# A change to a kernel

A Trainium2 kernel in raw Bass. Each change is traced through the code before it is run; then its result is given, and at the end why.

## The inputs

From the reference program:

~~~python
kernel_name = 'mk_adaln_d1_jaxref_r4_5ee368'
~~~

The reference program's inputs, by name, type and shape:

~~~text
L0_attn_x: float32 [4, 512, 512]
L0_attn_wq: float32 [512, 3072]
L0_attn_wkv_a: float32 [512, 192]
L0_attn_wkv_b: float32 [128, 4096]
L0_attn_wo: float32 [2048, 512]
L0_ffn_wa: float32 [512, 16]
L0_ffn_rg: float32 [16, 512, 256]
L0_ffn_rgb: float32 [16, 256]
L0_ffn_rw1: float32 [16, 512, 256]
L0_ffn_rb1: float32 [16, 256]
L0_ffn_rw2: float32 [16, 256, 512]
L0_ffn_rb2: float32 [16, 512]
L0_ffn_sg: float32 [2, 512, 256]
L0_ffn_sgb: float32 [2, 256]
L0_ffn_sw1: float32 [2, 512, 256]
L0_ffn_sb1: float32 [2, 256]
L0_ffn_sw2: float32 [2, 256, 512]
L0_ffn_sb2: float32 [2, 512]
L0_c: float32 [4, 512]
L0_wmod: float32 [512, 3072]
~~~

## The kernel

This version passes the check below. Parts that the changes do not touch are left out, as marked.

~~~python
from contextlib import ExitStack
import numpy as np
import concourse.bass as bass
from concourse import mybir
ALU = mybir.AluOpType
ACT = mybir.ActivationFunctionType
AX = mybir.AxisListType
F32 = mybir.dt.float32
F32R = mybir.dt.float32r
BF16 = mybir.dt.bfloat16
I32 = mybir.dt.int32
U32 = mybir.dt.uint32
# ... lines 13 to 37 left out
        self.n += 1
        self.eng.wait_ge(self.sem, self.base + self.n)
class Kernel:
    def __init__(self, nc, ctx, ins, out):
        self.nc, self.ctx, self.out = nc, ctx, out
        self.ins = ins
        self.sems = []
        d = lambda name, shape, dt: nc.dram_tensor(name, shape, dt, kind="Internal").ap()
        self.mod_d = d("mod_d", [B, VECS * D], F32)
        self.wqk_d = d("wqk_d", [H, P, 2, DC, P], F32)
        self.hT_d = d("hT_d", [B, P, DC, 2, S], F32)
        self.cT_d = d("cT_d", [B, P, 2, S], F32)
        self.kpe_d = d("kpe_d", [B, P, 2, S], F32)
        self.c_d = d("c_d", [B, P, TB, 2, P], F32)
        self.qpe_d = d("qpe_d", [B, H * HALF // P, P, P // HALF, S], F32)
        self.mhl_d = d("mhl_d", [H // 2, P, 2, 2, D], F32)
        self.w1s_d = d("w1s_d", [NE, P, DC, 2, 2 * F], F32)
        self.w2s_d = d("w2s_d", [NE, P, FC, 2, D], F32)
        self.base_d = d("base_d", [B, TB, P, D], F32)
        self.sum_d = d("sum_d", [B, TB, P, D], F32)
        self.h2_d = d("h2_d", [B * S, D], F32)
        self.h2T_d = d("h2T_d", [P, DC, 2, S], F32)
        self.y_d = d("y_d", [NBLK * PB, D], F32)
        self.ident = self.sb("ident", [P, P], F32)
    def sb(self, name, shape, dt, ctx=None):
        return (ctx or self.ctx).enter_context(self.nc.sbuf_tensor(name, shape, dt))
    def ps(self, name, shape, dt, ctx):
        return ctx.enter_context(self.nc.psum_tensor(name, shape, dt))
# ... lines 66 to 75 stand in the diff
    for n, (sh, sl, mh, ml) in enumerate(pairs):
        nc.tensor.matmul(out, sh, mh, start=n == 0, stop=False)
        nc.tensor.matmul(out, sh, ml, start=False, stop=False)
        last = nc.tensor.matmul(out, sl, mh, start=False, stop=n == len(pairs) - 1)
    return last
class Front:
    def __init__(self, K, ctx):
        sb = lambda n, s, d: K.sb(n, s, d, ctx)
        self.x0 = sb("f_x0", [P, TB, D], F32)
        self.mask = sb("f_mask", [P, S], BF16)
        self.st = sb("f_st", [P, TB, 6], F32)
        self.mv = sb("f_mv", [P, TB, 2], F32)
        self.ve = sb("f_ve", [P, TB], F32)
        self.rs = sb("f_rs", [P, TB], F32)
        self.half = sb("f_half", [P, TB], F32)
        self.csT = sb("f_csT", [P, DC, B], F32)
        self.x_in, self.t_in = [K.sem("p_x_in0"), K.sem("p_x_in1")], K.sem("p_t_in")
        self.pch, self.dch, self.step_v = K.sem("p_pch"), K.sem("p_dch"), K.sem("p_step_v")
        self.var_ok, self.rstd_ok, self.x_n = K.sem("p_var_ok"), K.sem("p_rstd_ok"), K.sem("p_x_n")
    def stats(self, nc, dve, b, x, seen):
        ch = Chain(dve, self.dch, b * (2 * TB))
        dve.wait_ge(self.x_in[seen[0]], seen[1])
        for t in range(TB):
            ch.n += 1
            nc.vector.bn_stats(self.st[:, t], x[:, t]).then_inc(ch.sem, 1)
        dve.wait_ge(ch.sem, ch.base + ch.n)
        dve.sem_inc(self.step_v, 1)
        for t in range(TB):
# ... lines 104 to 129 left out
        self.K = K
# ... lines 131 to 166 left out
def stage_front(K, N, X, A, W, modcol):
# ... lines 168 to 174 left out
    assert NG == TB == DC == 4 and ROPE + ROPE == P and 1 + FEW * (NG + 1) == H
# ... lines 176 to 180 left out
    with ExitStack() as ctx:
# ... lines 182 to 195 left out
        tab = N.rows
# ... lines 197 to 228 left out
        def sync(sp, late):
# ... lines 230 to 282 left out
            sp.dma_start(N.rows[:, :, :], K.ins["c_rope"].rearrange("a p n -> p a n")).then_inc(t_in, 16)
# ... lines 284 to 349 left out
        def scalar(act):
# ... lines 351 to 386 left out
            for u in range(2):
                act.sem_inc(out_h[u], 16)
                act.sem_inc(out_q[u], 16)
            act.sem_inc(out_k, KST)
            act.sem_inc(out_c, 16)
# ... lines 392 to 436 left out
        def vector(dve):
# ... lines 438 to 458 left out
            def mod_row(v):
# ... lines 460 to 469 left out
                dve.sem_inc(mod_ok, 1)
# ... lines 471 to 495 left out
            dve.sem_inc(q_rd, 2)
            for credit in (r_lo, k_rd, rot):
                dve.sem_inc(credit, 1)
# ... lines 499 to 664 left out
class SecondNorm:
    def __init__(self, K, ctx):
        self.K = K
# ... lines 668 to 672 left out
        self.rows = sb("n_rows", [P, 4, D], F32)
# ... lines 674 to 679 left out
    def sems(self, pre):
# ... lines 681 to 685 left out
    def prepare(self, pool):
        nc, ins = self.K.nc, self.K.ins["L0_ffn_sb2"]
        self.chain = Chain(pool, self.pch)
        self.cleared()
# ... lines 690 to 694 left out
    def cleared(self):
        for i in range(TB):
            self.K.nc.gpsimd.memset(self.acc[:, i], 0.0).then_inc(self.acc_used, 1)
    def load(self, pool, b):
        K = self.K
        pool.dma_start(self.x[:, :, :], K.ins["L0_attn_x"][b].rearrange("(t p) n -> p t n", p=P)).then_inc(self.loaded, 16)
        pool.dma_start(self.rows[:, :, :].rearrange("p v n -> p (v n)"),
                       K.mod_d[b:b + 1, 2 * D:6 * D].broadcast_to([P, 4 * D])).then_inc(self.loaded, 16)
    def steps(self, pool, b):
        K, nc, tt = self.K, self.K.nc, self.K.nc.gpsimd.tensor_tensor
# ... lines 705 to 716 left out
        row = lambda v: lambda i: self.rows[:, v:v + 1].broadcast_to([P, 1, D])
        tile_of = lambda src: lambda i: src[:, i:i + 1]
        tiles(t, self.acc, row(0), ALU.mult, ch.sem)
        self.cleared()
# ... lines 721 to 734 left out
    def last_share(self, dve, i):
        if i == 0:
            dve.wait_ge(self.loaded, 16 * SH + 32 * B)
        self.K.nc.vector.tensor_tensor(self.acc[:, i], self.acc[:, i], self.rows[:, 0], ALU.mult)
    def last_sums(self, dve, freed):
# ... lines 740 to 742 left out
        dve.sem_inc(freed, 1)
    def last_stats(self, i):
        self.K.nc.vector.bn_stats(self.st[:, i], self.x[:, i]).then_inc(self.dch, 1)
    def last_var(self, dve):
        dve.wait_ge(self.dch, 2 * TB)
        dve.sem_inc(self.step, 1)
# ... lines 749 to 760 left out
    def last_modulated(self, dve, h, v, op, n, done=None):
        for i in range(TB):
            dve.wait_ge(self.dch, n * TB + i + 1)
            ins = self.K.nc.vector.tensor_tensor(h[:, i], h[:, i], self.rows[:, v], op).then_inc(self.dch, 1)
        if done is not None:
            dve.wait_ge(self.dch, (n + 2) * TB)
            dve.sem_inc(done, 1)
# ... lines 768 to 776 left out
    def stats(self, dve, n):
        nc = self.K.nc
        dve.wait_ge(self.dch, n * (2 * TB) + TB)
        dve.sem_inc(self.step, 1)
# ... lines 781 to 784 left out
def stage_attention(K, N, X, A, front, rotated, mask_z):
# ... lines 786 to 792 left out
    with ExitStack() as ctx:
# ... lines 794 to 831 left out
        N.sems("a_")
# ... lines 833 to 877 left out
        with nc.Block() as block:
            @block.sync
            def _(sp):
# ... lines 881 to 920 left out
                            raw(u, e + v, (q + 2) % 4, False)
                def four(m, early, phase, ends=False):
                    for v in range(2):
                        for u in range(2):
                            head(m * 4 + v * 2 + u, m, v, u, min(early + v, 4), phase, not (ends and v))
                def load_wm():
                    for u in range(2):
                        sp.dma_start(wm[:, u], K.ins["L0_wmod"].rearrange("(c p) (v n) -> v p c n", p=P, n=D)[4 + u]
                                     ).then_inc(wm_in[u], 16)
                front_sync(sp, load_wm)
                sp.wait_ge(qp, 1)
                load_w(2, 0)
                last_rows(sp)
                A.stored(sp)
                for v in range(2):
                    load_m(v, v)
                four(0, 0, 0)
                four(1, 2, 0)
                with sp.Fori(2, DBL[0] - 1) as m:
                    four(m, 4, 0)
                four(DBL[0] - 1, 4, 0)
                for m in range(*DBL):
                    four(m, 4, 1)
                with sp.Fori(DBL[1], B * H // 4 - 1) as m:
                    four(m, 4, 2)
                sp.wait_ge(ws_out[1], 32 * (EARLY // 2 + EXTRA + 1))
                sp.dma_start(hT[:, 0].rearrange("p c s n -> p (c s n)").bitcast(F32),
                             K.w1s_d[E].rearrange("p c s n -> p (c s n)")).then_inc(K.shared_in, 16)
# ... lines 949 to 954 stand in the diff
                    s = b % 2
                    pool.dma_start(hT[:, s].rearrange("p c s n -> p (c s n)").bitcast(F32),
                                   K.hT_d[b].rearrange("p c s n -> p (c s n)")).then_inc(h_in[s], 16)
                    pool.dma_start(cT[:, s].rearrange("p s n -> p (s n)").bitcast(F32),
                                   K.cT_d[b].rearrange("p s n -> p (s n)")).then_inc(b_in[s], 16)
                    pool.dma_start(kpe[:, s].rearrange("p s n -> p (s n)").bitcast(F32),
                                   K.kpe_d[b].rearrange("p s n -> p (s n)")).then_inc(b_in[s], 16)
                def load_c(b):
                    pool.dma_start(cv[:, :, :, :].rearrange("p t s n -> p (t s n)").bitcast(F32),
                                   K.c_d[b].rearrange("p t s n -> p (t s n)")).then_inc(c_in, 16)
                def signs():
                    ch, m = Chain(pool, mod_ch), mrow[:, 1]
                    pool.wait_ge(mod_ev, 2)
                    ch.after(nc.gpsimd.tensor_scalar(msgn, m, 0.0, 2.0, ALU.is_ge, ALU.mult))
                    ch.after(nc.gpsimd.tensor_scalar(msgn, msgn, -1.0, None, ALU.add))
                    ch.after(nc.gpsimd.tensor_tensor(m, m, msgn, ALU.mult))
                    ch.after(nc.gpsimd.tensor_scalar(m, m, 0.25, None, ALU.max))
                    ch.after(nc.gpsimd.tensor_tensor(m, m, msgn, ALU.mult))
                    pool.dma_start(K.mod_d[:, 4 * D:6 * D], mrow[:, :, :].rearrange("b v n -> b (v n)")).then_inc(mod_out, 16)
                front_gpsimd(pool)
                N.prepare(pool)
                signs()
                pool.wait_ge(pv, 2)
                pool.wait_ge(mod_out, 16)
                N.load(pool, 0)
                pool.wait_ge(pv, 3)
                A.stored(pool)
                load(1)
                pool.wait_ge(h_in[1], 16)
                pool.sem_inc(landed_h, 1)
                pool.wait_ge(b_in[1], 32)
                pool.sem_inc(landed, 1)
                for b in range(1, B):
                    pool.wait_ge(pv, H * b)
                    load_c(b)
                    if b + 1 < B:
                        pool.wait_ge(qp, H * b)
                        pool.wait_ge(sc, 4 * H * b)
                        load(b + 1)
                    pool.wait_ge(c_in, 16 * b)
                    pool.sem_inc(landed_c, 1)
                    pool.wait_ge(ac, b * (PAIRS * TB) + TB)
                    pool.wait_ge(N.loaded, 16 * SH + 32 * b)
                    N.steps(pool, b - 1)
                    pool.dma_start(K.base_d[b - 1].rearrange("t p n -> p t n"), N.x[:, :, :]).then_inc(N.base_out, 16)
                    if b + 1 < B:
                        pool.wait_ge(h_in[(b + 1) % 2], 16 * (b // 2 + 1))
                        pool.sem_inc(landed_h, 1)
                        pool.wait_ge(b_in[(b + 1) % 2], 32 * (b // 2 + 1))
                        pool.sem_inc(landed, 1)
                    pool.wait_ge(N.base_out, 16 * b)
                    pool.wait_ge(N.h2_out, 16 * b)
# ... lines 1007 to 1012 stand in the diff
                    for i in range(TB):
                        act.wait_ge(mx, g * 4 + i + 1)
                        nc.scalar.activation(pr[i], pr[i], ACT.Exp, bias=nmax[:, i:i + 1], scale=-1.0,
                                             accum_out=rsum[:, i:i + 1]).then_inc(ex, 1)
                def shares(g):
                    act.wait_ge(rc, g + 1)
                    for i in range(TB):
                        nc.scalar.activation(pr[i], pr[i], ACT.Copy, scale=rinv[:, i:i + 1]).then_inc(nr, 1)
                def q_high(g):
                    act.wait_ge(qp, g + 1)
                    nc.scalar.activation(qT[:, 0], psX[:, :], ACT.Copy, scale=SCALE).then_inc(q_hi, 1)
                def o_high(n, half, bank=psY[:, :]):
                    act.wait_ge(pv, n * 2 + half + 1)
                    nc.scalar.activation(oT[:, :, 0, HALF_[half][0]], two_of(bank), ACT.Copy).then_inc(o_hi, 1)
                def p_high(g, u):
                    for k, (src, dst, _) in enumerate(groups):
                        act.wait_ge(pt, g * 3 + k + 1)
                        nc.scalar.activation(pT[:, u, 0, dst], src, ACT.Copy).then_inc(p_hi, 1)
                def split_high(b, i):
                    act.wait_ge(raw_in[b], (i // 2) * 48 + 48)
                    act.wait_ge(ws_out[b], (i // 2) * 32 + 32)
                    nc.scalar.activation(ws[:, b, 0], rw[:, b], ACT.Copy).then_inc(sp_hi, 1)
                def pair(n, v, early, last, phase, _):
                    for u in range(2):
                        g = n * 2 + u
                        todo = chunks(g, u, phase)
                        exps(g)
                        if not u and early:
                            if early == 1:
                                A.stored(act)
                            o_high(n - 1, 0)
                        split_high(*todo[0])
                        shares(g)
                        if not (last and u):
                            q_high(g + 1)
                        for c in todo[1:]:
                            split_high(*c)
                        if not u and early:
                            o_high(n - 1, 1)
                        p_high(g, u)
                front_scalar(act)
                for b in range(2):
                    act.sem_inc(ws_out[b], 32)
                q_high(0)
                last_query(act)
# ... lines 1058 to 1063 stand in the diff
                front_vector(dve)
                for landed_ in (landed_h, landed, landed_c):
                    dve.sem_inc(landed_, 1)
                dve.sem_inc(o_lo, 1)
                dve.sem_inc(ac, TB)
                dve.wait_ge(mask_z, 2)
                def softmax(g, between):
                    for i in range(TB):
                        dve.wait_ge(sc, g * 4 + max(i + 1, 2))
                        dve.sem_inc(step_d, 1)
                        w = (i + 1) * P
                        nc.vector.tensor_tensor_reduce(out=pr[i], in0=score[i][:, 0:w], in1=mask[:, S - w:S], scale=-1.0,
                                                       scalar=3e38, op0=ALU.add, op1=ALU.min,
                                                       accum_out=nmax[:, i:i + 1]).then_inc(mx, 1)
                    between()
                    dve.wait_ge(ex, g * 4 + 4)
                    nc.vector.reciprocal(rinv, rsum).then_inc(rc, 1)
                def mod_row(u):
                    dve.wait_ge(mod_mm, u + 1)
                    if u:
                        nc.vector.tensor_copy(mrow[:, u], spare_bank[u]).then_inc(mod_ev, 1)
                    else:
                        nc.vector.tensor_scalar(mrow[:, u], spare_bank[u], 1.0, None, ALU.add).then_inc(mod_ev, 1)
                def q_low(g):
                    dve.wait_ge(q_hi, g + 1)
                    nc.vector.scalar_tensor_tensor(out=qT[:, 1], in0=psX[:, :], scalar=SCALE, in1=qT[:, 0].bitcast(F32),
                                                   op0=ALU.mult, op1=ALU.subtract).then_inc(q_lo, 1)
                def o_low(n, half, bank=psY[:, :]):
# ... lines 1092 to 1116 left out
                        if not (last and u):
                            q_low(g + 1)
                        if not early:
                            mod_row(u)
                        if early and not u:
                            add_out(n - 1, 0)
                        if first:
                            add_out(n - 1, 2)
                        for c in todo[1:]:
                            split_low(*c)
                        if first and not last:
                            add_out(n - 1, 3, psY[:, :])
                        if early and not u:
                            o_low(n - 1, 1)
                        p_low(g, u)
                        if norm is not None:
                            N.stats_of(dve, norm, v * 2 + u)
                            if u and v:
                                N.stats(dve, norm)
                q_low(0)
                run(dve, pair, True)
                add_out(*rest[0], ends[0])
                for half in range(2):
                    o_low(B * PAIRS - 1, half, (psY if half == 0 else psX)[:, :])
                for i, (n, t) in enumerate(rest):
                    if i == 0:
                        continue
                    add_out(n, t, ends[i % 2])
# ... lines 1145 to 1150 stand in the diff
                    pe.wait_ge(landed_h, g // H + 1)
                    pe.wait_ge(w_in[u], (g // 2) * 16 + 16)
                    pe.wait_ge(p_lo, transposed * 3 + 1)
                    h_ = lambda c, s: hT[:, bass.ds((g // H) % 2, 1), c, s].rearrange("p a n -> p (a n)")
                    split3(nc, psX[:, :], [(wqk[:, u, 0, c], wqk[:, u, 1, c], h_(c, 0), h_(c, 1))
                                           for c in range(DC)]).then_inc(qp, 1)
                def scores(g, u):
                    pe.wait_ge(landed, g // H + 1)
                    pe.wait_ge(q_lo, g + 1)
                    pe.wait_ge(q_in[u], (g // 2) * 16 + 16)
                    for i in range(TB):
                        w = (i + 1) * P
                        q = slice(i * P, (i + 1) * P)
                        out = score[i][:, 0:w]
                        k_ = lambda src, s: src[:, bass.ds((g // H) % 2, 1), s, 0:w].rearrange("p a n -> p (a n)")
                        nc.tensor.matmul(out, qT[:, 0, q], k_(cT, 0), start=True, stop=False)
                        nc.tensor.matmul(out, qT[:, 0, q], k_(cT, 1), start=False, stop=False)
                        nc.tensor.matmul(out, qT[:, 1, q], k_(cT, 0), start=False, stop=False)
                        nc.tensor.matmul(out, qpe[:, u, q], k_(kpe, 0), start=False, stop=False)
                        nc.tensor.matmul(out, qpe[:, u, q], k_(kpe, 1), start=False, stop=True).then_inc(sc, 1)
                def values(n, half, bank=psY[:, :], ahead=0):
                    pe.wait_ge(landed_c, n // PAIRS + 1)
                    pe.wait_ge(p_lo, n * 6 + 7)
                    if half == 0:
                        pe.wait_ge(ac, n * 4 + TB - ahead)
                    elif ahead == 0:
                        pe.wait_ge(o_lo, n * 2 + 2)
                    parts = [(j, i, k, cs, ps) for j, i, k in HALF_[half][1] for cs, ps in ((0, 0), (0, 1), (1, 0))]
# ... lines 1179 to 1208 left out
                            pe.wait_ge(mod_ev, 2)
                        if early:
                            if u:
                                output(n - 1, 1 - v, 1)
                            else:
                                values(n - 1, 0)
                        if not (last and u):
                            qproj(g + 1, 1 - u, g)
                        if not early:
                            mod(u)
                        if early:
                            if u:
                                output(n - 1, 1 - v, 2)
                                if not last:
                                    output(n - 1, 1 - v, 3, psY[:, :], 1)
                            else:
                                output(n - 1, 1 - v, 0)
                                values(n - 1, 1)
                        if not (last and u):
                            pe.wait_ge(q_lo, g + 2)
                        transposes(g)
                front_tensor(pe)
                pe.sem_inc(ot, 1)
                qproj(0, 0, 0)
                pe.wait_ge(*rotated)
                run(pe, pair)
                for i, (n, t) in enumerate(rest):
                    output(n, n % 2, t, ends[i % 2], 1)
# ... lines 1237 to 1242 stand in the diff
    LAST = B - 1
    RS = 3
    XS = 4
    NA = 8
    NG = 8
    NS = E + E * E + NBLK + P
    NK = NBLK + 1
    NP = 13
    JL = NBLK // XS
    with ExitStack() as ctx:
        sb = lambda n, s, d, c=ctx: K.sb(n, s, d, c)
        w2 = sb("s_w2", [P, SH, FC, 2, D], F32R)
        ring1 = sb("s_ring1", [P, B, DC, 2, S], F32R)
        ring2 = sb("s_ring2", [P, RS, FC, 2, D], F32R)
        hT = ring1
        yT = ring2[:, 1:RS].rearrange("p r f s n -> p (r f) s n")
        got = [ring1[:, n // (NG // 2) * 2].rearrange("p c s n -> p (c s) n").bitcast(F32) for n in range(NG)]
        late = ring1[:, 1]
        ys = sb("s_y", [P, 2, D], F32)
        gbr = sb("s_gb", [P, D], F32)
        with ExitStack() as own:
            lt = sb("s_lt", [2 * E, S], F32, own)
        oh = sb("s_oh", [P, XS, P], F32R)
        with ExitStack() as own:
            hx = sb("s_hx", [P, 2, TB, D], F32, own)
        with ExitStack() as own:
            xT = sb("s_xT", [P, 2, 2, DC, PB], F32R, own)
            eT = sb("s_eT", [P, 2, 2, FC, PB], F32R, own)
        bs = hx[:, 1, 2:TB].bitcast(F32R)
        at = sb("s_at", [P, NA, D], F32)
# ... lines 1273 to 1291 left out
        small = N.rows[:, 0, 0:NS]
        braw = N.rows[0:48, 1:3]
        xg = N.rows
# ... lines 1295 to 1314 left out
        before = small[:, E:E + E * E].rearrange("p (e f) -> p e f", f=E)
# ... lines 1316 to 1318 left out
        total = [N.rows, N.acc, N.t, N.x]
# ... lines 1320 to 1327 left out
        py = pl[:, 0:FC * PB]
# ... lines 1329 to 1343 left out
        pre1_in, pre2_in, rw1_in, rw2_in = many("pre1_in", RS), many("pre2_in", RS), many("rw1_in", RS), many("rw2_in", RS)
        landed1, landed2 = sem("landed1"), sem("landed2")
        x_in, tr, x_hi, x_lo = many("x_in", XS), sem("tr"), sem("x_hi"), sem("x_lo")
        bs_hi, bs_ok, oh_ok = sem("bs_hi"), sem("bs_ok"), sem("oh_ok")
        fo, eg, em, et, e_hi, e_lo = sem("fo"), sem("eg"), sem("em"), sem("et"), sem("e_hi"), sem("e_lo")
        step_e, step_p = sem("step_e"), sem("step_p")
        oo, yo_ok, y_out = sem("oo"), sem("yo_ok"), many("y_out", 2)
        r_in, s_in, g4_in = many("r_in", NT), {0: sem("s_in0"), 2: sem("s_in2")}, sem("g4_in")
        late_out, late_in = sem("late_out"), sem("late_in")
        a_ok, cch, o_ok, o_out = sem("a_ok"), sem("cch"), sem("o_ok"), many("o_out", NA)
        N.sems("s_")
        turn = lambda c, b: b * DC + c
        spot = lambda c, b: po[:, 1] if b in (1, 2) and c % 2 else (px[:, :] if b else pgf[:, c])
        def blocks(eng, step):
            for u in range(XS):
                step(0, u)
            with eng.Fori(1, JL - 1) as j:
                for u in range(XS):
                    step(j, u)
            for j in (JL - 1, JL):
                for u in range(XS):
                    if j * XS + u < NBLK:
                        step(j, u)
        def left(j, u, n):
            return not isinstance(j, int) or j * XS + u + n < NBLK
        def past(j, u, n):
            return not isinstance(j, int) or j * XS + u >= n
        tiles_m = {LAST: [[], [0], [1], [2, 3, 4, 5, 6, 7, 8]], 2: [[9], [10], [11], []]}
# ... lines 1372 to 1377 stand in the diff
                    if dst1 is not None:
                        sp.dma_start(dst1.rearrange("p c s n -> p (c s n)").bitcast(F32),
                                     K.w1s_d[e].rearrange("p c s n -> p (c s n)")).then_inc(s1, 16)
                    if dst2 is not None:
                        sp.dma_start(dst2.rearrange("p f s n -> p (f s n)").bitcast(F32),
                                     K.w2s_d[e].rearrange("p f s n -> p (f s n)")).then_inc(s2, 16)
                def sums(b):
                    sp.dma_start(bt[:, :, :], K.base_d[b].rearrange("t p n -> p t n")).then_inc(bt_in, 16)
                def gbs(b):
                    sp.dma_start(gbr[:, :], K.mod_d[b:b + 1, 5 * D:6 * D].broadcast_to([P, D])).then_inc(gb_in, 16)
# ... lines 1388 to 1397 stand in the diff
                sp.dma_start(row[:, 0:1], K.ins["c_row"]).then_inc(c_in, 16)
                sp.dma_start(trif, K.ins["c_const"][2]).then_inc(c_in, 16)
                for e in range(SH):
                    weights(None, w2[:, e], E + e, None, sw2_in[e])
                gbs(0)
                sp.wait_ge(acc_free, 1)
                sums(0)
                sp.wait_ge(h_lo, LAST * DC)
                sp.dma_start(K.h2T_d.rearrange("p c s n -> p (c s n)"),
                             hT[:, 2].rearrange("p c s n -> p (c s n)").bitcast(F32)).then_inc(late_out, 16)
                sp.wait_ge(h3_ok, 1)
                sp.dma_start(K.h2_d[LAST * S:B * S].rearrange("(t p) n -> p t n", p=P), h3[:, :, :]).then_inc(h3_out, 16)
                for p in (0, 32):
                    for n, (name, o) in enumerate((("rgb", 0), ("rb1", F))):
                        sp.dma_start(braw[p:p + E, 0, o:o + F], K.ins["L0_ffn_" + name]).then_inc(br_in, 16)
                    sp.dma_start(braw[p:p + E, 1], K.ins["L0_ffn_rb2"]).then_inc(br_in, 16)
                sp.wait_ge(up, NU)
                weights(ring1[:, 0], None, 0, pre1_in[0], None)
                keep(0)
                gbs(1)
                sp.wait_ge(bt_out, 16)
                sums(1)
                sp.wait_ge(late_out, 16)
                weights(ring1[:, 2], None, 2, pre1_in[2], None)
                sp.wait_ge(up, 2 * NU)
                weights(ring1[:, 1], None, 1, pre1_in[1], None)
                sp.wait_ge(taken, 1)
                weights(None, ring2[:, 0], 0, None, pre2_in[0])
                sp.wait_ge(pre1_in[0], 16)
                sp.sem_inc(landed1, 1)
                sp.wait_ge(pre2_in[0], 16)
                sp.sem_inc(landed2, 1)
# ... lines 1430 to 1432 left out
                for e in (1, 2):
                    sp.wait_ge(pre1_in[e], 16)
                    sp.sem_inc(landed1, 1)
                    sp.wait_ge(pre2_in[e], 16)
                    sp.sem_inc(landed2, 1)
# ... lines 1438 to 1440 left out
                def expert(e, i, s):
                    done = sp.value_load(lead[0:1, bass.ds(e - 2, 1)], min_val=1, max_val=NBLK)
                    sp.wait_ge(fo, done)
                    sp.sem_inc(step_p, 1)
# ... lines 1445 to 1450 left out
                    sp.sem_inc(landed1, 1)
                    sp.wait_ge(rw2_in[s], i * 16)
                    sp.sem_inc(landed2, 1)
# ... lines 1454 to 1459 left out
                sp.sem_inc(step_p, 1)
# ... lines 1461 to 1477 left out
            def _(pool):
# ... lines 1479 to 1490 left out
                def store(k):
                    pool.wait_ge(yo_ok, k + 1)
                    pool.dma_start(K.y_d[k * PB:(k + 1) * PB, :], yo[:, k % 2]).then_inc(y_out[k % 2], 16)
                pool.wait_ge(token_ok, 1)
                pool.wait_ge(tab_ok, 1)
                pool.wait_ge(h3_out, 16)
                load_x(0)
                pool.wait_ge(bs_ok, 1)
                for k in range(1, XS):
                    load_x(k)
                for k in range(NBLK):
                    if k + XS < NBLK:
                        pool.wait_ge(tr, k + 1)
                        load_x(k + XS)
                    if k:
                        store(k - 1)
                store(NBLK - 1)
                for v in range(2):
                    pool.wait_ge(y_out[v], 16 * ((NBLK - v + 1) // 2))
                for i, t in enumerate(turns):
                    if i >= NG:
                        pool.wait_ge(o_ok, i - NG + 1)
                    if i >= AHEAD:
                        pool.wait_ge(r_in[turns[i - AHEAD]], 32)
                    for k in range(TOP):
                        pool.indirect_dma_start(out=got[i % NG][:, i % (NG // 2) * TOP + k], out_offset=None, in_=K.y_d,
                                                in_offset=bass.IndirectOffsetOnAxis(ap=pos[:, k, t:t + 1], axis=0)
# ... lines 1518 to 1523 stand in the diff
                def logits(b):
                    act.wait_ge(lg, b + 1)
                    src = px if b == LAST else po[:, 0]
                    nc.scalar.activation(lt[:, :], src[0:2 * E, :], ACT.Copy).then_inc(lt_ok, 1)
                def gelu(b, m):
                    n = place_of[b] * NU + m
                    act.wait_ge(gate, n + 1)
                    if m >= 2 or place_of[b] == B - 1:
                        act.wait_ge(y_lo, n - 1)
                    elif b:
                        act.wait_ge(base_ok, place_of[b] * TB - 1 + m)
                    nc.scalar.activation(ys[:, m % 2], pg[:, m % 2, 0], ACT.Gelu, bias=bT[:, m % FC, m // FC:m // FC + 1]).then_inc(ge, 1)
                def y_high(b, m):
                    act.wait_ge(y_ok, place_of[b] * NU + m + 1)
                    nc.scalar.activation(yT[:, m, 0], ys[:, m % 2], ACT.Copy).then_inc(y_hi, 1)
                def affinity():
                    act.wait_ge(lg_t, B)
                    nc.scalar.activation(af, pl[:, 0:NT * E].rearrange("p (t e) -> p t e", e=E), ACT.Sigmoid).then_inc(sig, 1)
                for c in range(DC):
                    h_high(0, c)
                act.wait_ge(wa_in, 48)
                act.wait_ge(wa_zero, 1)
                nc.scalar.activation(wa[:, :, 0:E], waf[:, :, :], ACT.Copy).then_inc(wa_hi, 1)
                for m in range(2):
                    h_high(1 + m, 0)
                    h_high(1 + m, 1)
                    if m == 0:
# ... lines 1551 to 1585 left out
                def step(j, u):
                    k = j * XS + u
                    if left(j, u, 1):
# ... lines 1589 to 1592 left out
                        act.wait_ge(oo, k - 1)
                    if left(j, u, 2):
                        one_hot(k + 2, (u + 2) % XS)
                    act.wait_ge(fo, k + 1)
                    nc.scalar.activation(y2[:, u % 2], pg[:, u % 2, 0, 0:F], ACT.Gelu).then_inc(eg, 1)
                    act.wait_ge(et, k + 1)
                    if not past(j, u, 1):
                        act.wait_ge(bs_ok, 1)
                    nc.scalar.activation(eT[:, u % 2, 0], py.rearrange("p (f n) -> p f n", f=FC), ACT.Copy).then_inc(e_hi, 1)
                blocks(act, step)
                def scaled(i):
                    t = turns[i]
                    act.wait_ge(r_in[t], 32)
                    if i >= NA:
                        act.wait_ge(o_out[i % NA], 16)
                    nc.scalar.activation(at[:, i % NA], got[i % NG][:, i % (NG // 2) * TOP], ACT.Copy, scale=wt[:, 0, t:t + 1]).then_inc(a_ok, 1)
                act.wait_ge(oo, NBLK)
                for m in range(NU):
                    gelu(LAST, m)
                    y_high(LAST, m)
                    for i in tiles_m[LAST][m]:
                        scaled(i)
                for m in range(NU):
                    gelu(2, m)
                    y_high(2, m)
                    if m < NU - 1:
                        scaled(9 + m)
                for i in range(12, 16):
# ... lines 1621 to 1626 stand in the diff
                ch = Chain(dve, dch)
                def h_low(b, c):
                    dve.wait_ge(h_hi, turn(c, b) + 1)
                    tt_(hT[:, b, c, 1], spot(c, b), hT[:, b, c, 0].bitcast(F32), ALU.subtract).then_inc(h_lo, 1)
                def times(b, m):
                    n = place_of[b] * NU + m
                    dve.wait_ge(up, n + 1)
                    dve.wait_ge(ge, n + 1)
                    v.scalar_tensor_tensor(out=ys[:, m % 2], in0=pg[:, m % 2, 1], scalar=bT[:, m % FC, SH + m // FC:SH + m // FC + 1],
                                           in1=ys[:, m % 2], op0=ALU.add, op1=ALU.mult).then_inc(y_ok, 1)
                def y_low(b, m):
                    dve.wait_ge(y_hi, place_of[b] * NU + m + 1)
                    tt_(yT[:, m, 1], ys[:, m % 2], yT[:, m, 0].bitcast(F32), ALU.subtract).then_inc(y_lo, 1)
                def update(b, t):
                    n = b * TB + t
                    if t == 0:
                        dve.wait_ge(bt_in, 16 * b + 16)
                        dve.wait_ge(gb_in, 16 * b + 16)
                    dve.wait_ge(sh_o, n + 1)
                    tt_(ys[:, t % 2], po[:, t % 2], gbr[:, :], ALU.mult).then_inc(so_ok, 1)
                    dve.wait_ge(so_ok, n + 1)
                    tt_(bt[:, t], bt[:, t], ys[:, t % 2], ALU.add).then_inc(base_ok, 1)
                def constants_():
                    dve.wait_ge(c_in, 48)
                    ch.after(v.tensor_copy(tri[:, :], trif))
                    ch.after(v.tensor_scalar(ids, blk[:, 0:NT], float(P), row[:, 0:1], ALU.mult, ALU.add))
                def best(m, hot):
                    if hot is oh1:
# ... lines 1655 to 1666 left out
                def ranked():
# ... lines 1668 to 1675 left out
                    dve.sem_inc(rk_ok, 1)
# ... lines 1677 to 1697 left out
                def tables():
# ... lines 1699 to 1714 left out
                    dve.sem_inc(tab_ok, 1)
# ... lines 1716 to 1783 left out
                def rows(k, j, u):
                    dve.wait_ge(oo, k + 1)
                    if not isinstance(j, int) or j > 0:
                        dve.wait_ge(y_out[u % 2], j)
                    v.tensor_copy(yo[:, u % 2], po[:, u % 2]).then_inc(yo_ok, 1)
# ... lines 1789 to 1796 left out
                def step(j, u):
                    k = j * XS + u
                    if left(j, u, 1):
# ... lines 1800 to 1802 left out
                    if past(j, u, 1):
                        rows(k - 1, (j * 2 + (u - 1) // 2) * 16, u + 1)
# ... lines 1805 to 1811 left out
                    if isinstance(j, int) and j == JL - 1:
# ... lines 1813 to 1816 left out
                        if u == TB - 1:
                            dve.sem_inc(base3, 1)
                blocks(dve, step)
                rows(NBLK - 1, (NBLK - 1) // 2 * 16, NBLK - 1)
# ... lines 1821 to 1854 left out
                        dve.wait_ge(s_in[b], 16)
                    tt_(a, a, total[b][:, t], ALU.add).then_inc(o_ok, 1)
                    done[0] = n + 2
                def whole(i):
                    weighted(i)
                    finish(i)
                for m in range(NU):
                    times(LAST, m)
                    y_low(LAST, m)
                    if m == 1:
                        dve.wait_ge(g4_in, 16 * B)
                        dve.wait_ge(base3, 1)
                    for i in tiles_m[LAST][m]:
                        if i < 2 * TB:
                            combine([i])
                        else:
                            whole(i)
                for m in range(NU):
                    times(2, m)
                    y_low(2, m)
                    if m < NU - 1:
                        whole(9 + m)
                for i in (12, 13, 14):
                    weighted(i)
                finish(12)
                finish(13)
                weighted(15)
                finish(14)
# ... lines 1883 to 1888 stand in the diff
                        pe.wait_ge(h_lo, n if b == LAST and c else n - 1)
                    src = N.h if b in (0, LAST) else hx[:, b % 2]
                    for t in range(TB):
                        m = nc.tensor.transpose(spot(c, b)[:, t * P:(t + 1) * P], src[:, t, c * P:(c + 1) * P], K.ident[:, :])
                    m.then_inc(x_t, 1)
                def router(b):
                    pe.wait_ge(h_lo, turn(DC - 1, b) + 1)
                    if b:
                        pe.wait_ge(lt_ok, b)
                    dst = px[:, :] if b == LAST else po[:, 0]
                    for c in range(DC):
                        for s_ in range(2):
                            m = nc.tensor.matmul(dst, wa[:, c], hT[:, b, c, s_], start=c + s_ == 0, stop=c + s_ == DC)
                    m.then_inc(lg, 1)
                def by_token(b):
                    pe.wait_ge(lt_ok, b + 1)
                    for t in range(TB):
                        o = (b * TB + t) * E
                        m = nc.tensor.matmul(pl[:, o:o + E], lt[:, t * P:(t + 1) * P], two[:, :], start=True, stop=True)
                    m.then_inc(lg_t, 1)
                def first_(b, m, a, done, between=None):
                    n = place_of[b] * NU + m
                    e, f = m // FC, m % FC
                    h = late if b == 2 else hT[:, b]
                    if a == 0 and n >= 2:
                        pe.wait_ge(y_ok, n - 1)
                    if b == 0:
                        pe.wait_ge(sw1_in[e], 16)
# ... lines 1917 to 2105 left out
                part(1, 3, (1, 2))
                pe.sem_inc(step_e, 1)
                now, old = (expert(0), place(0)), None
                pe.wait_ge(bs_ok, 1)
                pe.wait_ge(y_ok, 2 * NU)
                for k in range(NBLK):
                    ahead = step(k, *now, old)
                    now, old = ahead, now
                first_(LAST, 0, 0, gate)
                pe.wait_ge(yo_ok, NBLK - 2)
                out(NBLK - 1, (NBLK - 1) % XS, *old)
                for m in range(NU):
                    if m:
                        first_(LAST, m, 0, gate)
                    first_(LAST, m, 1, up)
                closing(LAST)
                pe.wait_ge(late_in, 16)
                for m in range(NU):
                    first_(2, m, 0, gate)
                    first_(2, m, 1, up)
                closing(2)
def program(nc, ins, out):
    with ExitStack() as ctx:
        K = Kernel(nc, ctx, ins, out)
        K_N = ExitStack()
        with K_N:
            N = SecondNorm(K, K_N)
# ... lines 2133 to 2138 stand in the diff
                A = Batch(K, att, hT)
                X = Front(K, att)
                stage_attention(K, N, X, A, *stage_front(K, N, X, A, W, modcol))
            K.free_sems()
            stage_ffn(K, N, hT)
_INS = ["L0_attn_x", "L0_attn_wq", "L0_attn_wkv_a", "L0_attn_wkv_b", "L0_attn_wo", "L0_ffn_wa", "L0_ffn_rg",
        "L0_ffn_rgb", "L0_ffn_rw1", "L0_ffn_rb1", "L0_ffn_rw2", "L0_ffn_rb2", "L0_ffn_sg", "L0_ffn_sgb",
        "L0_ffn_sw1", "L0_ffn_sb1", "L0_ffn_sw2", "L0_ffn_sb2", "L0_c", "L0_wmod"]
def constants():
    inv = (np.float32(1.0) / np.float32(10000.0) ** (np.arange(HALF, dtype=np.float32) * np.float32(2.0)
                                                     / np.float32(ROPE))).astype(np.float32)
    ang = (np.arange(S, dtype=np.float32)[:, None] * inv[None, :]).astype(np.float32)
    cos, sin = np.tile(np.cos(ang).T, (P // HALF, 1)), np.tile(np.sin(ang).T, (P // HALF, 1))
    sign = np.where(np.arange(P) < ROPE, 1.0, -1.0)[:, None]
    rope = np.stack([cos * SCALE, sin * SCALE, cos, sin * sign]).astype(np.float32)
    k, m = np.arange(P)[:, None], np.arange(P)[None, :]
    const = np.stack([k == m, np.where(m > k, -1e30, 0.0), k < m]).astype(np.float32)
    e, f = np.arange(E)[:, None], np.arange(E)[None, :]
    small = np.concatenate([E - np.arange(E), (f < e).ravel(), np.arange(NBLK), np.arange(P)]).astype(np.float32)[None, :]
    row = np.arange(P, dtype=np.float32)[:, None]
    return {"c_rope": rope, "c_const": const, "c_small": small, "c_row": row}
def kernel(**inputs):
    import concourse.bacc as _bacc
    from concourse.bass_utils import run_bass_kernel_spmd as _run
    nc = _bacc.Bacc("TRN2", target_bir_lowering=False, num_devices=1)
    arrays, ins = {}, {}
    for name, a in [(n, inputs[n]) for n in _INS] + list(constants().items()):
        a = np.ascontiguousarray(a)
# ... lines 2167 to 2172 left out
~~~

## The check

Each version is built for the chip and then run in the instruction-level simulator with its race detector on. The run must end, and the outputs must be finite and agree with the reference within bounds. A version can fail by a data race, a semaphore race, a deadlock, NaN or inf, wrong values, a read of memory that it has not written, or a refusal by the build. The simulator fills memory that was never written with NaN and refuses most reads of bytes that still belong to an earlier tile.

## Change 1, to the kernel above

~~~diff
--- before.py
+++ after.py
@@ -66,10 +66,12 @@
     def sem(self, name):
         self.sems.append(self.nc.alloc_semaphore(name=name))
         return self.sems[-1]
+    def old_sems(self):
+        nums = sorted(x.num for x in self.sems)
+        assert nums == list(range(nums[0], nums[-1] + 1))
+        return range(nums[0], nums[-1] + 1)
     def free_sems(self):
-        self.nc.all_engine_barrier()
-        self.nc.clear_and_free_semaphores(self.sems)
-        self.nc.all_engine_barrier()
+        self.nc.extend_free_semaphores(list(self.old_sems()))
         self.sems = []
 def split3(nc, out, pairs):
     last = None
@@ -949,6 +951,7 @@
                 four(B * H // 4 - 1, 4, 2, True)
                 for b in range(2):
                     sp.wait_ge(ws_out[b], 32 * ((B * H + EXTRA) // 2 + 1))
+                sp.sem_inc(K.left, 1)
             @block.gpsimd
             def _(pool):
                 def load(b):
@@ -1007,6 +1010,9 @@
                     N.load(pool, b)
                 pool.dma_start(N.h[:, :, :], K.h2_d[0:S].rearrange("(t p) n -> p t n", p=P)).then_inc(K.rows_in, 16)
                 pool.wait_ge(N.loaded, 16 * SH + 32 * B)
+                pool.wait_ge(K.left, 4)
+                pool.sem_clear(K.old_sems())
+                pool.sem_inc(K.cleared, 1)
             @block.scalar
             def _(act):
                 def exps(g):
@@ -1058,6 +1064,7 @@
                 run(act, pair)
                 for half in range(2):
                     o_high(B * PAIRS - 1, half, (psY if half == 0 else psX)[:, :])
+                act.sem_inc(K.left, 1)
             @block.vector
             def _(dve):
                 dve.sem_inc(p_lo, 1)
@@ -1145,6 +1152,7 @@
                     if n == B * PAIRS - 1:
                         dve.wait_ge(ac, n * 4 + t + 1 + TB)
                         N.last_share(dve, t)
+                dve.sem_inc(K.left, 1)
             @block.tensor
             def _(pe):
                 def qproj(g, u, transposed):
@@ -1237,6 +1245,7 @@
                     if i == 0:
                         values(B * PAIRS - 1, 0, ahead=1)
                         values(B * PAIRS - 1, 1, psX[:, :], 1)
+                pe.sem_inc(K.left, 1)
 def stage_ffn(K, N, w1):
     nc = K.nc
     NU = SH * FC
@@ -1372,6 +1381,7 @@
         with nc.Block() as block:
             @block.sync
             def _(sp):
+                sp.wait_ge(K.cleared, 1)
                 def rows(b, s):
                     sp.dma_start(hx[:, s], K.h2_d[b * S:(b + 1) * S].rearrange("(t p) n -> p t n", p=P)).then_inc(hx_in[s], 16)
                 def weights(dst1, dst2, e, s1, s2):
@@ -1388,10 +1398,10 @@
                 def keep(b):
                     sp.wait_ge(base_ok, b * TB + TB)
                     sp.dma_start(K.sum_d[b].rearrange("t p n -> p t n"), bt[:, :, :]).then_inc(bt_out, 16)
+                rows(1, 1)
                 sp.dma_start(waf[:, :, :], K.ins["L0_ffn_wa"].rearrange("(c p) e -> p c e", p=P)).then_inc(wa_in, 16)
                 sp.dma_start(bst[0:SH], K.ins["L0_ffn_sgb"]).then_inc(wa_in, 16)
                 sp.dma_start(bst[SH:2 * SH], K.ins["L0_ffn_sb1"]).then_inc(wa_in, 16)
-                rows(1, 1)
                 rows(2, 0)
                 weights(w1[:, 1], None, E + 1, sw1_in[1], None)
                 sp.dma_start(small, K.ins["c_small"].broadcast_to([P, NS])).then_inc(c_in, 16)
@@ -1518,6 +1528,7 @@
                                                 ).then_inc(r_in[t], 16)
             @block.scalar
             def _(act):
+                act.wait_ge(K.cleared, 1)
                 def h_high(b, c):
                     act.wait_ge(x_t, turn(c, b) + 1)
                     nc.scalar.activation(hT[:, b, c, 0], spot(c, b), ACT.Copy).then_inc(h_hi, 1)
@@ -1621,6 +1632,7 @@
                     scaled(i)
             @block.vector
             def _(dve):
+                dve.wait_ge(K.cleared, 1)
                 over = lambda a: a.unsqueeze(2).broadcast_to([P, NT, E])
                 under = lambda a: a.unsqueeze(1).broadcast_to([P, NT, E])
                 tt_, v = nc.vector.tensor_tensor, nc.vector
@@ -1883,6 +1895,7 @@
                 finish(15)
             @block.tensor
             def _(pe):
+                pe.wait_ge(K.cleared, 1)
                 def x_trans(b, c):
                     n = turn(c, b)
                     if n >= 6:
@@ -2133,6 +2146,7 @@
             with ExitStack() as own:
                 W = Weights(K, own)
             hT = K.sb("a_hT", [P, 2, DC, 2, S], F32R, K_N)
+            K.left, K.cleared = nc.alloc_semaphore(name="x_left"), nc.alloc_semaphore(name="x_cleared")
             K.rows_in, K.shared_in = nc.alloc_semaphore(name="x_rows_in"), nc.alloc_semaphore(name="x_shared_in")
             modcol = N.b2[:, 0:B * 2 * DC].rearrange("p (b v c) -> p b v c", b=B, v=2)
             with ExitStack() as att:
~~~

### Trace

1. The diff, in order.
 - `free_sems`: the barrier, clear, barrier sequence goes. `extend_free_semaphores(list(self.old_sems()))` takes its place, and `old_sems` asserts a contiguous number range.
 - Attention block: sync, scalar, vector and tensor each end with `sem_inc(K.left, 1)`. gpsimd ends with `wait_ge(K.left, 4)`, `sem_clear(K.old_sems())`, `sem_inc(K.cleared, 1)`.
 - FFN block: sync, scalar, vector and tensor begin with `wait_ge(K.cleared, 1)`.
 - `rows(1, 1)` moves ahead of the three `wa_in` DMAs.
 - `program`: `K.left` and `K.cleared` are allocated straight from `nc`.

2. Does the clear wipe its own handshake? `K.left` and `K.cleared` come from `nc.alloc_semaphore`, not `K.sem`, so they are not in `K.sems`. They sit beside `x_rows_in` and `x_shared_in`, which must survive as well. The contiguity assert fails if some `K.sem` number was taken before these four and others after. The `Weights` and `SecondNorm` constructors are largely left out, so this is not decided by printed lines. `N.sems("a_")` and the Front semaphores come later, inside the attention stage. Nothing printed breaks the assert.

3. Does the handshake end? Four increments of 1 come from sp, act, dve and pe; pool waits for 4. Before it pool waits for `N.loaded >= 16 * SH + 32 * B`, which its own loads raise. None of the four waits on `K.cleared` before its `K.left`. Each `cleared` wait needs 1 and one increment arrives. No cycle.

4. Can a late increment of an old semaphore land after the clear? The last `o_high` raises `o_hi`; `o_low(B * PAIRS - 1, half)` on the vector engine consumes it by its name and pairing, though its body is left out. The last matmul groups feed `add_out`, and dve waits for `ac >= n * 4 + t + 1 + TB` before each `last_share`. `split_high` work ends with sp waiting for both `ws_out` counts, `32 * ((B * H + EXTRA) // 2 + 1)`. On pool, `base_out` and `h2_out` reach `16 * b` inside the loop, for b = 1, a middle b, and B-1. The shared-weight DMA into `hT[:, 0]` raises `K.shared_in`, which is not cleared. The increments of cleared semaphores followed here are collected by some wait that precedes the clear, so the clear looks ordered.

5. Are waits on old semaphores finished before the clear? Each engine's `sem_inc(K.left, 1)` stands after its last wait in its own stream. Waits are passed in stream order, so a cleared count cannot strand one. This closes.

6. Is the moved `rows(1, 1)` safe? It writes `hx[:, 1]` from `h2_d[S:2S]`. Those rows left through `h2_out`, awaited by pool before it clears; sp follows `K.cleared`. The space under `hx` may be old attention memory, but its matmul, activation and `add_out` users are collected as in step 4. Nothing found there.

7. The removed barriers ordered more than semaphores. Which last accesses have no completion increment? In the attention block's vector tail:
 `dve.wait_ge(ac, n * 4 + t + 1 + TB)`
 `N.last_share(dve, t)`
 and then the new `dve.sem_inc(K.left, 1)`. The body of `last_share` is
 `self.K.nc.vector.tensor_tensor(self.acc[:, i], self.acc[:, i], self.rows[:, 0], ALU.mult)`
 with no `then_inc`. It reads `N.rows[:, 0]` and writes `N.acc[:, i]`. For the last tile the wait on `ac` collects the preceding add, not this multiply.

8. Does `dve.sem_inc(K.left, 1)` stand for that multiply's completion? The Trainium skill's PSUM page separates engine instructions from semaphore instructions run by the sequencer. The latter wait only until earlier instructions are dispatched, and the page requires the increment on the producer or on a drain. The code keeps that habit elsewhere: `last_var` has `dve.wait_ge(self.dch, 2 * TB)` before `dve.sem_inc(self.step, 1)`. Here there is no such wait and no semaphore that could carry one.

9. Who touches the same bytes next? In the FFN, `small = N.rows[:, 0, 0:NS]`. After `sp.wait_ge(K.cleared, 1)`, sync issues `rows(1, 1)`, three `wa_in` loads, `rows(2, 0)`, a weight load, then
 `sp.dma_start(small, K.ins["c_small"].broadcast_to([P, NS])).then_inc(c_in, 16)`.
 No wait is printed between them. The chain is: multiply dispatched, `K.left` reaches 4, pool clears, `K.cleared` becomes 1, sp writes `N.rows[:, 0, 0:NS]`. The multiplies read all of `N.rows[:, 0]`, so columns 0 to NS-1 are read and written with no completion edge printed. Time separates them in practice by several DMA issues, but that is not an order.

10. Does another wait close it? The vector engine's later `last_sums` takes `N.acc`; its body is left out, and no printed wait is seen to cover `last_share`. The same gap may cover `N.acc` as a same-engine write then read, which the Trainium skill's VectorE page says needs a semaphore (or an intervening op). In the printed lines, sync's earlier FFN instructions wait for nothing from dve but `K.left`, through `K.cleared`. Formerly the two `all_engine_barrier()` calls stood exactly here. Whether leaving `nc.Block()` drains the engines is not shown. If it does, and the engines also wait for one another there, the read is ordered after all.

11. PSUM and the other engines: pe's first FFN transposes wait for `K.cleared`, after dve evacuated its banks up to the awaited `ac`. `last_share` touches no PSUM. Scalar's first FFN writes wait on `x_t` too. These hold.

12. Weighing: the handshake counts, the clear and the moved load hold on printed lines. The one access for which no printed wait is seen is the last `last_share`, which makes no increment, against the sync DMA into `small` and perhaps the later use of `N.acc`. A race detector that follows completion edges should report it on any schedule. The remaining doubt is an unseen drain at block exit. The forecast is a data race on `N.rows[:, 0]` or `N.acc`.

Verdict before the run: it fails with a data race (chance of passing: 37 in 100).

### Result

The version failed with a semaphore race.

~~~text
SemaphoreRace: Pool (I-9029) drains, which waits for semaphore $214  to reach 16, the software DGE's count for the DMAs it queued on it, but the semaphore is at 0 after being decremented or cleared by Pool (I-1338) without a dma_reset: on hardware Pool is still waiting (dma_reset the semaphore before clearing it).
~~~

## Trying a fix

The message names a Pool drain, I-9029, that waits for semaphore $214 to stand at 16, the count the software DGE keeps for DMAs Pool queued on it. The semaphore stands at 0 because Pool's I-1338 cleared it; that is `pool.sem_clear(K.old_sems())`. Which name has number 214 is not printed. Pool's DMAs raise old semaphores such as `h_in`, `b_in`, `c_in` and `N.base_out`, by 16 each. Change 1 replaced `clear_and_free_semaphores` with a bare clear, which zeroes the value but leaves the DGE's expected count. A later drain then waits for ever. The repair must reset that record over the whole cleared range, after `K.left` reaches 4 and before the clear. No other clear is printed.

~~~diff
--- before.py
+++ after.py
@@ -1012,4 +1012,5 @@
                 pool.wait_ge(N.loaded, 16 * SH + 32 * B)
                 pool.wait_ge(K.left, 4)
+                pool.dma_reset(K.old_sems())
                 pool.sem_clear(K.old_sems())
                 pool.sem_inc(K.cleared, 1)
~~~

The reset drops the expected counts for exactly the numbers that the clear sets to 0, so the drain no longer waits for 16 on $214. Pool has awaited its printed DMAs on old semaphores by then, and `K.rows_in` is outside the range. Two risks remain: a DMA in left-out lines whose completion nobody awaited, and the uncollected `last_share` of steps 7 to 10, which this stop may have hidden. The handshake otherwise stays as it was, so a pass is somewhat likelier than not. Chance of passing: 64 in 100.

The patched version passed the check.

The run confirms that resetting before the clear removes the stop; it was not made on a chip. The patch cures the fault: the range that is cleared is now also reset. It gives up nothing of the change, since the handshake and the early `rows(1, 1)` stay and the barriers stay removed. The `last_share` race of the forecast was not reported. That `h_in`, `b_in`, `c_in` and `N.base_out` lie in the cleared range rests on lines left out. No other printed place needs the reset.

## Why change 1 failed

The message supplies the deciding rule: a semaphore that counts software-DGE DMAs needs a `dma_reset` before it is cleared, because its value is not the only record. Before the change, `nc.clear_and_free_semaphores(self.sems)` between two barriers stood here; likely that helper included the reset, but its body is not printed. By the message a chip would hang at the drain.

The trace in hindsight. Steps 2 and 3 were not refuted, nor was the answer that step 4 gave to its own question: the patched version keeps its waits and passed. But step 4 asked only whether a late increment could land after `pool.sem_clear(K.old_sems())`, and closed with "the clear looks ordered". The trace treated a semaphore as its value alone. The missing check was to ask what else the replaced `nc.clear_and_free_semaphores` did for semaphores raised by `pool.dma_start(...)`.

Step 5 was false: it held that a cleared count cannot strand a wait, but Pool's later drain is such a wait. Step 12 repeated the error by saying that the clear holds.

Steps 7 to 10 named a race on `N.rows[:, 0]`, from `last_share` having no increment. The patched version keeps those lines and passed the race detector, so the forecast was not borne out there. Step 10 itself left a closing drain at block exit open, yet step 12 let the race decide the forecast. Whether the detector counts such a drain is not shown. Step 8's page rule about sequencer increments stands for the chip, unsettled by this pass.

To carry over. Wherever a kernel clears or decrements semaphores, as when a hand-written `sem_clear` replaces a helper, list which of them are raised by gpsimd-issued DMAs, and check that a `dma_reset` of those comes first. Otherwise a later Pool drain can still be waiting for the count that was taken away.
